# A change to a kernel

A Trainium2 kernel in raw Bass. Each change is traced through the code before it is run; then its result is given, and at the end why.

## The inputs

From the reference program:

~~~python
kernel_name = 'mk_early_fusion_d1_tok_img768_r4_15b259'
~~~

The reference program's inputs, by name, type and shape:

~~~text
x: float32 [32, 224, 224, 3]
txt: float32 [32, 77, 192]
L0_tok_W: float32 [192, 768]
L0_tok_b: float32 [192]
L0_tok_cls_token: float32 [1, 1, 192]
L0_tok_pos_embed: float32 [1, 197, 192]
L0_attn_Wq: float32 [192, 192]
L0_attn_bq: float32 [192]
L0_attn_Wk: float32 [192, 192]
L0_attn_bk: float32 [192]
L0_attn_Wv: float32 [192, 192]
L0_attn_bv: float32 [192]
L0_attn_Wo: float32 [192, 192]
L0_attn_bo: float32 [192]
L0_ffn_Wsc: float32 [192, 4]
L0_ffn_bsc: float32 [4]
L0_ffn_W1c: float32 [4, 192, 768]
L0_ffn_b1c: float32 [4, 768]
L0_ffn_W2c: float32 [4, 768, 192]
L0_ffn_b2c: float32 [4, 192]
L0_ffn_Wsu: float32 [192, 4]
L0_ffn_bsu: float32 [4]
L0_ffn_W1u: float32 [4, 192, 768]
L0_ffn_b1u: float32 [4, 768]
L0_ffn_W2u: float32 [4, 768, 192]
L0_ffn_b2u: float32 [4, 192]
~~~

## The kernel

This version passes the check below. Parts that the changes do not touch are left out, as marked.

~~~python
from contextlib import ExitStack
import numpy as np
import concourse.bass as bass
from concourse import mybir
F32 = mybir.dt.float32
BF16 = mybir.dt.bfloat16
F32R = mybir.dt.float32r
U32 = mybir.dt.uint32
ALU = mybir.AluOpType
ACT = mybir.ActivationFunctionType
AX = mybir.AxisListType
P = 128
B = 32
D = 192
NPATCH, NTXT = 196, 77
S = 1 + NPATCH + NTXT
HEADS, HD = 12, 16
JG, GH, SLOT = 3, 4, 32
# ... lines 19 to 21 left out
TL = S - 2 * P
NG = B // 4
KC = 96
EC = 6
EPS = 1e-5
DV = D + 8
BIG = -1e30
SCALE = 0.25
NE = 8
# ... lines 31 to 37 left out
ROWS = 256
# ... lines 39 to 41 left out
DEPTH = 4
TILES = -(-(CT + UT) // DEPTH) * DEPTH
RN = CT * ROWS
# ... lines 45 to 49 left out
RW = RC + 2
GROUP = 3
EARLY = -(-(N - 2 * (N // NG) - NX * (ROWS - 1)) // ROWS)
NOWHERE = 2.0 ** 14
AWAY = 2.0 ** 17
KTH = CT
CONSTS = dict(valid=COLS, ids=COLS, away=COLS, seg=NX * COLS, seg9=NX * UNIT, seg96=NX * FLAT, quarter=4, rank=NX, base=2 * NX,
              kth=KTH, tile=TILES, rows=TILES, lane=1, one=2 * NX)
# ... lines 58 to 65 stand in the diff
HURRIED = {"8": LAST + 7, "9": LAST + 8, "10": LAST + 8, "11": LAST + 9, "12": LAST + 9}
FINAL = {LAST + 7: [use for use in STEADY if use[0] not in ("ATt", "WO", "WOt")] + [("ATt", "8"), ("WO", 4), ("WOt", "8")],
         LAST + 8: [("RK", "12")]}
def item(lag, t):
    if isinstance(lag, str):
        if HURRIED.get(lag) == t:
            return NG - 1
        g, rest = divmod(t - int(lag), 4)
        return g if rest == 0 and 0 <= g < NG - (lag in HURRIED) else None
# ... lines 75 to 78 left out
        for use, lag in FINAL.get(t, uses) if uses is STEADY else uses:
# ... lines 80 to 82 left out
GEN, RND = ordinals(STEADY), ordinals(ROUNDS)
# ... lines 84 to 87 left out
        self.new, self.pre, self.mid, self.at, self.fin, self.end = (item(k, t) for k in range(6))
        self.hurried = t >= LAST + 7
        self.tail = {k: item(str(k), t) for k in (0, 1, 7, 8, 9, 10, 11, 12)}
# ... lines 91 to 93 left out
        self.c, at = {}, 0
# ... lines 95 to 97 left out
        self.before = sb("before", [P, P])
        self.ones = sb("ones", [P, P])
        self.ident = sb("ident", [P, P])
# ... lines 101 to 136 left out
    at = slice(lo - start, hi - start)
# ... lines 138 to 173 left out
        at = GROUP * part + k
# ... lines 175 to 183 left out
def attention(nc, block, sem, H, A, K, rows_d, sorted_d, list_d, out):
    ctx = ExitStack()
    with ctx:
        def sb(name, shape, dt=F32):
            return ctx.enter_context(nc.sbuf_tensor(name, shape, dt))
        def ps(name, shape, dt=F32):
            return ctx.enter_context(nc.psum_tensor(name, shape, dt))
        def sems(name, n):
# ... lines 192 to 200 stand in the diff
        base = sb("base", [P, 2, D])
        w_emb = sb("w_emb", [P, EC, D])
        w_qkv = sb("w_qkv", [P, 2, 3 * D + NE])
        w_o = sb("w_o", [P, 2, DV])
        w_oT = sb("w_oT", [KC, 2, 2 * KC + 1])
        w_r = sb("w_r", [P, 3, NE])
# ... lines 207 to 210 left out
        xT = [sb(f"xT{i}", [P, EC, NPATCH + 1]) for i in range(2)]
# ... lines 212 to 218 left out
        ropeA = sb("ropeA", [P, 2, 2 * D])
        ropeB = sb("ropeB", [P, 2, 2 * D])
# ... lines 221 to 228 stand in the diff
        rec = sb("rec", [P, 3, HEADS])
        att = sb("att", [P, 2, D])
        biasb = att
# ... lines 232 to 236 left out
        ropeAt = sb("ropeAt", [P, 2 * D])
        ropeBt = sb("ropeBt", [P, 2 * D])
# ... lines 239 to 241 left out
        slots = sb("slots", [P, 3])
        low, keep, unit = (slots[:, i:i + 1] for i in range(3))
        Vt = [[sb(f"Vt{i}_{k}", [P, HEADS, HD + 1]) for k in range(4)] for i in range(2)]
# ... lines 245 to 257 left out
        R = ps("round_banks", [P, 4, 512])
# ... lines 259 to 265 left out
        tail_in = sems("tail_in", 4)
# ... lines 267 to 273 stand in the diff
        rstd_ready = sems("rstd_ready", 4)
# ... lines 275 to 278 left out
        rr_ready, rrt_ready = sem("rr_ready"), sem("rrt_ready")
# ... lines 280 to 282 left out
        nmax_ready = sem("nmax_ready")
        mrow_in = [sems(f"mrow{j}_in", 2) for j in range(JG)]
# ... lines 285 to 289 left out
        nobody_set, padded = sem("nobody_set"), sem("padded")
# ... lines 291 to 297 stand in the diff
        LN1, LN2, LN1T, LN2T = range(4)
# ... lines 299 to 302 left out
        def lanes(b):
            return slice(SLOT * (b % 4), SLOT * (b % 4) + TL)
        def tok(k):
            return slice(k * P, (k + 1) * P)
# ... lines 307 to 312 left out
        def _(sp):
            def load_x(b):
                sp.dma_start(xT[b % 2][:], A["xT"][b]).then_inc(x_in[b % 2], 16)
            def load_txt(b):
                sp.dma_start(h[b % 8][IMG1:P, 1, :], A["txt"][b, 0:TXT1, :]).then_inc(txt_in[b % 4], 16)
            def load_tail(g):
                for k in range(4):
                    sp.dma_start(ht[g % 4][lanes(k), :], A["txt"][4 * g + k, TXT1:NTXT, :]).then_inc(tail_in[g % 4], 16)
            for t in map(Turn, range(TURNS)):
# ... lines 322 to 365 left out
                if t.tail[9] is not None:
# ... lines 367 to 369 left out
                    sp.wait_ge(g_emptied[bank("WOt", g)], nth("WOt", g))
# ... lines 371 to 373 left out
                if t.end is not None:
# ... lines 375 to 377 left out
                    sp.wait_ge(g_emptied[bank("WO", b)], nth("WO", b))
# ... lines 379 to 382 left out
                if t.mid is not None:
                    b = t.mid
                    sp.wait_ge(g_emptied[bank("MT", b)], nth("MT", b))
                    for w in range(2):
                        q, m = HX[b % 3][HD + w:P:SLOT, 1].bitcast(F32), mT[:, w, :].bitcast(F32)
                        sp.dma_start(q[:, 0, 0:2 * P], m[0:GH, :]).then_inc(mrow_in[0][b % 2], 16)
                        sp.dma_start(q[:, 0:JG, 2 * P:S],
                                     m[HEADS:, 0:JG * SLOT].rearrange("i (j r) -> i j r", r=SLOT)[:, :, 0:TL]).then_inc(mrow_in[0][b % 2], 16)
                    for j in range(1, JG):
                        for w in range(2):
                            q, m = HX[b % 3][HD + w:P:SLOT, 1].bitcast(F32), mT[:, w, :].bitcast(F32)
                            sp.dma_start(q[:, j, 0:2 * P], m[GH * j:GH * j + GH, :]).then_inc(mrow_in[j][b % 2], 16)
# ... lines 395 to 401 left out
            sp.wait_ge(tails_out, 192 * NG)
            sp.wait_ge(padded, 16 * (1 + NX + 2))
            sp.wait_ge(pos_ready, NG + 2)
            sp.sem_inc(H.left, 1)
        @block.tensor
        def _(pe):
# ... lines 408 to 412 left out
            def filled(use, i, mm):
                mm.then_inc(g_filled[bank(use, i)], 1)
            def have(use, i):
                pe.wait_ge(g_emptied[bank(use, i)], nth(use, i))
            def fill_round(use, i):
                if RND[use, i]:
# ... lines 419 to 426 stand in the diff
                g = fill(f"E{k}", b)
                cols, m = (slice(0, P), P) if k == 0 else (slice(P, NPATCH + 1), IMG1)
                for c in range(EC):
                    mm = pe.matmul(g[0:m, 0:D], xT[b % 2][:, c, cols], w_emb[:, c, :], start=(c == 0), stop=(c == EC - 1))
                filled(f"E{k}", b, mm)
            def turn_tokens(use, i, src, tiles):
                g = fill(use, i)
                for c in range(2):
                    for k in range(tiles):
                        x = src[:, k, c * KC:(c + 1) * KC] if tiles > 1 else src[:, c * KC:(c + 1) * KC]
                        mm = pe.transpose(g[0:KC, (c * tiles + k) * P:(c * tiles + k + 1) * P], x, ident[:])
# ... lines 438 to 443 left out
            def project_out(b):
                have("AT", b)
                g = fill("WO", b)
                for k in range(2):
                    o = g[:, k * DV:(k + 1) * DV]
                    pe.matmul(o, attT[:, 0, tok(k)], w_o[0:KC + 1, 0, :], start=True, stop=False)
                    mm = pe.matmul(o, attT[0:KC, 1, tok(k)], w_o[0:KC, 1, :], start=False, stop=True)
                filled("WO", b, mm)
            def sum_router():
                for c in range(2):
                    mm = pe.matmul(R[0:KC, 0, 0:NE], K.ones[0:KC, 0:KC], w_r[0:KC, c, :], start=(c == 0), stop=(c == 1))
                mm.then_inc(summed, 1)
            def fold_router():
                pe.wait_ge(centred, 2)
                for c, cols in enumerate((slice(0, KC + 1), slice(KC + 1, 2 * KC + 1))):
                    for k in range(2):
                        mm = pe.matmul(R[0:cols.stop - cols.start, 1, c * NE:(c + 1) * NE], w_oT[:, k, cols], w_rc[:, k, :],
                                       start=(k == 0), stop=(k == 1), skip_group_check=True)
                mm.then_inc(folded, 1)
            def turn_heads(use, i, src, tiles, groups):
                g = fill(use, i)
                for n, j in enumerate(groups):
                    for k in range(tiles):
                        x = src[:, k] if tiles > 1 else src[:]
                        mm = pe.transpose(g[:, (n * tiles + k) * P:(n * tiles + k + 1) * P],
                                          x[:, j * GH:(j + 1) * GH, :].rearrange("p h d -> p (h d)"), ident[:])
                filled(use, i, mm)
            def maxs(b, j):
                fill_round(f"M{j}", b)
                hi, lo = HX[b % 3][:, 0], HX[b % 3][:, 1]
                for k, at in ((1, P), (0, 0)):
                    keys = slice(0, (k + 1) * P)
                    for q, x, n, first in ((hi, lo, SLOT, True), (lo, hi, HD, False)):
                        for i in range(GH):
                            rows = slice(SLOT * i, SLOT * i + n)
                            mm = pe.matmul(R[:, i, at:at + (k + 1) * P], q[rows, j, tok(k)], x[rows, JG + j, keys],
                                           start=first, stop=not first, skip_group_check=True)
                mm.then_inc(r_filled, 1)
            def maxs_tail(b):
# ... lines 483 to 487 left out
                for j in range(JG):
                    for i in range(GH):
                        rows = slice(SLOT * i, SLOT * (i + 1))
                        mm = pe.matmul(R[SLOT * j:SLOT * j + TL, i, 0:S], Qt[b // 4 % 2][rows, j, b % 4, :], lo[rows, JG + j, 0:S],
                                       start=False, stop=True, skip_group_check=True)
                mm.then_inc(r_filled, 1)
            def scores(b, j):
# ... lines 495 to 497 left out
                for klo, qlo, n, at in ((0, 0, S, 0), (P, P, S - P, S), (2 * P - o, 2 * P, TL, 2 * S - P)):
                    m = min(P, KW - klo)
                    for x, q, deep, first in ((lo, hi, SLOT, True), (hi, lo, HD + 2, False)):
                        for i in range(GH):
                            rows = slice(SLOT * i, SLOT * i + deep)
                            mm = pe.matmul(R[0:m, i, at:at + n], x[rows, JG + j, klo:klo + m], q[rows, j, qlo:qlo + n],
                                           start=first, stop=not first, skip_group_check=True)
                mm.then_inc(r_filled, 1)
            def values(b, j):
# ... lines 507 to 509 left out
                for k, (lo, n, at) in enumerate(((0, S, 0), (P, S - P, S), (2 * P, TL, 2 * S - P))):
                    for i in range(GH):
                        v = V[b % 4][:, k, GH * j + i, :] if k < 2 else Vt[b // 4 % 2][b % 4][:, GH * j + i, :]
                        mm = pe.matmul(g[SLOT * i:SLOT * i + HD + 1, lo:S], v, pt[:, i, at:at + n], start=(k == 0), stop=(k == 2),
                                       tile_position=(0, SLOT * i), skip_group_check=True)
                filled(f"PV{j}", b, mm)
            def rank(u):
                pe.wait_ge(oh_ready, u + 1)
                g, n = fill("RK", u), NX * UNIT
                mine = K.OH[:, 0, :, u * UNIT:(u + 1) * UNIT]
                pe.matmul(g[:, 0:n], K.before[:], mine, start=True, stop=True)
                filled("RK", u, pe.matmul(g[:, n:2 * n], K.ones[:], mine, start=True, stop=True))
            def turn_values(use, i, src, cols):
                g = fill(use, i)
                for j in range(JG):
                    mm = pe.transpose(g[:, j * P:(j + 1) * P], src[:, j, cols], ident[:])
                filled(use, i, mm)
            for t in map(Turn, range(TURNS)):
# ... lines 528 to 568 left out
                if t.tail[1] is not None:
                    g = t.tail[1]
                    pe.wait_ge(rrt_ready, g + 1)
# ... lines 572 to 577 left out
                if t.tail[0] is not None:
                    if t.t == 0:
                        pe.wait_ge(consts_in, 16 * len(loads))
# ... lines 581 to 592 left out
                if t.at is not None:
                    have("V0", t.at)
                    have("V1", t.at)
                    have("Vt", t.at // 4)
                    values(t.at, 0)
                if t.fin is not None:
                    have("UT0", t.fin)
                    have("UT1", t.fin)
                    turn_tokens("AT", t.fin, att, 2)
# ... lines 602 to 609 stand in the diff
                if t.pre is not None:
                    pe.wait_ge(rr_ready, 2 * t.pre + 2)
                    turn_heads("KQ0", t.pre, rr, 2, (0, 1))
                    turn_heads("KQ1", t.pre, rr, 2, (2, 3))
                if t.mid is not None:
# ... lines 615 to 621 stand in the diff
                if t.tail[0] is not None:
                    project("Vt", t.tail[0], xntT, w_qkv, 0, slice(2 * D, 3 * D + NE))
                if t.pre is not None:
                    turn_heads("KQ2", t.pre, rr, 2, (4, 5))
                if t.fin is not None:
                    project_out(t.fin)
# ... lines 628 to 633 stand in the diff
            act.wait_ge(consts_set, n_set)
            def take(use, i):
# ... lines 636 to 639 left out
            def copy_tokens(use, i, dst, tiles):
                g = take(use, i)
                emptied(use, i, act.activation(dst[0:KC, :, :], g[0:KC, 0:2 * tiles * P].rearrange("p (c t) -> p c t", c=2), ACT.Copy))
            def copy_values(use, i, k):
                g = take(use, i)
                if k == 0:
                    act.wait_ge(std_ready, i + 1)
# ... lines 647 to 652 stand in the diff
            def attended(b, j):
                g = take(f"PV{j}", b)
                emptied(f"PV{j}", b, act.activation(Usb[b % 2][:, j, :], g[:, 0:S], ACT.Copy))
            def copy_heads(b, c):
                g = take(f"KQ{c}", b)[:].rearrange("p (j t) -> p j t", j=2)
                for lo, hi in ((0, 1), (1, 2)) if c == 1 else ((0, 2),):
                    dst, src = HX[b % 3][:, 0, 2 * c + lo:2 * c + hi, 0:2 * P], g[:, lo:hi, :]
                    if 2 * c + lo < JG:
                        ins = act.activation(dst, src, ACT.Copy)
                    else:
# ... lines 663 to 668 stand in the diff
                if t.tail[11] is not None:
                    act.wait_ge(z_ready, t.tail[11] + 1)
                    act.activation(ez[:], z[:], ACT.Exp).then_inc(e_ready, 1)
                if t.pre is not None:
# ... lines 673 to 683 stand in the diff
                        act.wait_ge(tails_copied, 4 * g)
                    src = take("KQt0", g)[:].rearrange("p (j q t) -> p j q t", q=4, t=SLOT)[:, :, :, 0:TL]
                    act.activation(HXt[:, 0, 0:JG], src[:, 0:JG], ACT.Copy)
                    act.activation(HXt[:, 0, JG:4], src[:, JG:4], ACT.Identity, scale=keep, bias=unit).then_inc(tails_rounded, 1)
                    act.activation(Qt[g % 2][:], src[:, 0:JG], ACT.Copy).then_inc(tails_rounded, 1)
# ... lines 689 to 692 left out
                if t.tail[8] is not None and not t.hurried:
                    if t.tail[8]:
                        act.wait_ge(g_filled[bank("WOt", t.tail[8] - 1)], nth("WOt", t.tail[8] - 1))
# ... lines 696 to 701 left out
                if t.fin is not None:
                    if t.fin:
                        act.wait_ge(g_filled[bank("WO", t.fin - 1)], nth("WO", t.fin - 1))
                    copy_tokens("AT", t.fin, attT, 2)
                if t.hurried and t.tail[8] is not None:
                    act.wait_ge(g_filled[bank("WOt", t.tail[8] - 1)], nth("WOt", t.tail[8] - 1))
# ... lines 708 to 711 left out
                if t.mid is not None:
                    if t.mid:
                        for j in range(JG):
                            act.wait_ge(mrow_in[j][(t.mid - 1) % 2], (64 if j == 0 else 32) * ((t.mid - 1) // 2 + 1))
                    g = take("MT", t.mid)
                    act.activation(mT[:, 0, :], g[0:HEADS + GH, 0:2 * P], ACT.Copy).then_inc(m_rounded, 1)
                if t.at is not None:
                    weights(t.at, 2)
                if t.tail[0] is not None:
# ... lines 721 to 723 left out
                    act.activation(by_token[:, UNIT * g + UNIT - 1, :], src[:, D:DV], ACT.Copy, scale=stdt[:]).then_inc(scores_in, 1)
# ... lines 725 to 731 left out
        def _(pool):
            for x in (nm, *ht):
                pool.memset(x[:], 0.0).then_inc(zeroed, 1)
            for x in HX:
                pool.memset(x[:, :, JG:2 * JG, S:KW].bitcast(F32), 0.0).then_inc(zeroed, 1)
# ... lines 737 to 756 left out
            def root_stdt(g):
                if g:
                    pool.wait_ge(g_emptied[bank("Vt", g - 1)], nth("Vt", g - 1))
                pool.wait_ge(rstd_ready[LN1T], g + 1)
                pool.tensor_tensor(stdt[:], veps[:, LN1T, 0:1], rstd[:, LN1T, 0:1], ALU.mult).then_inc(stdt_ready, 1)
            def causal(b, j):
                x, o = PT[(JG * b + j) % 2], SLOT * (b % 4)
                pool.wait_ge(exps, JG * b + j + 1)
                for at in (0, S):
# ... lines 766 to 771 stand in the diff
                    pool.wait_ge(g_filled[bank("KQ2", b - 1)], nth("KQ2", b - 1))
# ... lines 773 to 780 left out
            for t in map(Turn, range(TURNS)):
# ... lines 782 to 789 left out
                if t.end is not None:
# ... lines 791 to 796 stand in the diff
                send(t.t, 1)
# ... lines 798 to 803 stand in the diff
                if t.at is not None:
                    causal(t.at, 1)
                if t.pre is not None:
                    rope_add(t.pre, 1)
                    b = t.pre
                    if t.tail[1] is not None:
# ... lines 810 to 815 stand in the diff
                if t.tail[0] is not None:
                    g = t.tail[0]
                    pool.wait_ge(g_emptied[bank("QKt", g)], nth("QKt", g))
                    if g:
                        pool.wait_ge(g_filled[bank("KQt1", g - 1)], nth("KQt1", g - 1))
                    pool.tensor_tensor(rrt[:, :, 0:HD], ropeAt[:].rearrange("p (h d) -> p h d", d=HD),
                                       ropeBt[:].rearrange("p (h d) -> p h d", d=HD), ALU.add).then_inc(rrt_added, 1)
                    pool.wait_ge(rrt_added, g + 1)
                    pool.tensor_copy(rrt[:, :, HD:SLOT], rrt[:, :, 0:HD]).then_inc(rrt_ready, 1)
# ... lines 825 to 835 left out
        def _(dve):
            for x in V:
                dve.memset(x[:], 1.0).then_inc(consts_set, 1)
            for i in range(2):
                for k in range(4):
                    dve.memset(Vt[i][k][:], 0.0).then_inc(vt_zeroed, 1)
# ... lines 842 to 847 left out
            dve.tensor_tensor(base[:], base[:], biasb[:], ALU.add).then_inc(base_set, 1)
            dve.tensor_copy(identb[:], ident[:]).then_inc(consts_set, 1)
            dve.wait_ge(consts_in, 16 * len(loads))
            dve.tensor_copy(tmask[:], tmask_f[:]).then_inc(consts_set, 1)
# ... lines 852 to 857 left out
            dve.memset(R[:, :, 3 * P:512], 0.0).then_inc(consts_set, 1)
            dve.wait_ge(base_set, 1)
            dve.wait_ge(vt_zeroed, 8)
            for i in range(2):
                for k in range(4):
                    dve.memset(Vt[i][k][lanes(k), :, HD:HD + 1], 1.0).then_inc(consts_set, 1)
            dve.wait_ge(consts_set, n_set)
            def take(use, i):
                dve.wait_ge(g_filled[bank(use, i)], nth(use, i))
# ... lines 867 to 886 stand in the diff
                g = take(f"KQ{c}", b)[:].rearrange("p (j t) -> p j t", j=2)
                dve.wait_ge(heads_rounded, JG * b + c + 1)
                js = slice(2 * c, 2 * c + 2)
# ... lines 890 to 912 left out
            def finish_scores(x, by):
# ... lines 914 to 916 left out
                dve.scalar_tensor_tensor(x, x, by, w_r[:, 2, :], ALU.mult, ALU.add).then_inc(scores_done, 1)
# ... lines 918 to 925 left out
            def rotate(use, i, k, a, b):
                g = take(use, i)
                pair = lambda x: x.rearrange("p (m two) -> p m two", two=2)
                dve.tensor_tensor(a, g[:, 0:2 * D], cosw[:, k, :], ALU.mult)
                emptied(use, i, dve.tensor_tensor(pair(b), pair(g[:, 0:2 * D])[:, :, ::-1], pair(sinw[:, k, :]), ALU.mult))
# ... lines 931 to 966 left out
            def position(u):
                pmax, mine, n = K.pmax[:, cols(u), :], K.OH[:, 0, :, cols(u)], NX * UNIT
                over_c = lambda x: bc(x.rearrange("p (e a) -> p e a", a=1), per_unit)
                dve.wait_ge(oh_ready, u + 1)
                dve.tensor_tensor(K.key[:, :, cols(u)], mine, bc(pmax[:, :, 0].rearrange("p (a c) -> p a c", a=1), per_unit), ALU.mult)
                then(dve.reciprocal(mx[:], pmax))
                dve.tensor_tensor(K.meta[:, :, cols(u), 0].rearrange("p s c -> p c s"), pmax, mx[:], ALU.mult)
                g = take("RK", u)
                then(dve.tensor_tensor_scan(flat(run_[:]), C["seg9"], g[:, n:2 * n], 0.0, ALU.mult, ALU.add))
                then(dve.tensor_tensor(flat(rk[:]), flat(run_[:]), g[:, n:2 * n], ALU.subtract))
                emptied("RK", u, dve.tensor_tensor(flat(rk[:]), flat(rk[:]), g[:, 0:n], ALU.add))
                dve.wait_ge(g_emptied[bank("RK", u)], nth("RK", u))
                then(dve.tensor_tensor(rk[:], rk[:], over_c(K.cnt[:]), ALU.add))
                then(dve.tensor_tensor(rk[:], rk[:], mine, ALU.mult))
                then(dve.tensor_tensor(K.cnt[:], K.cnt[:], run_[:, :, UNIT - 1], ALU.add))
                then(dve.tensor_reduce(posf[:], rk[:].rearrange("p e c -> p c e"), AX.X, ALU.add))
                dve.tensor_tensor(K.pos[:, 0, cols(u)], posf[:], C["away"][:, cols(u)], ALU.add).then_inc(pos_ready, 1)
            def pads():
                for half in range(2):
                    dve.tensor_scalar(K.padpos[:, half, :], K.cnt[:], float(half * P), C["lane"], ALU.add, ALU.add).then_inc(pos_ready, 1)
            def early_tiles():
                then(dve.tensor_tensor(K.counts[:, 0:NX], K.cnt[:], C["base"][:, 0:NX], ALU.subtract))
                then(dve.tensor_scalar(K.counts[:, 0:NX], K.counts[:, 0:NX], float(1 - ROWS), None, ALU.add))
                count_tiles(dve, K, then, NX)
                dve.tensor_scalar(K.skip[:, 0:NX], K.nt[:, 0:NX], -float(ROWS), float(RN), ALU.mult, ALU.add)
                dve.memset(K.used[:], 0.0)
                then(dve.tensor_tensor_scan(K.first[:, 0:NX], C["one"][:, 0:NX], K.nt[:, 0:NX], 0.0, ALU.mult, ALU.add))
                place_tiles(dve, K, then, NX, 0, EARLY, K.past[:], K.past[:], K.tex[:], 0)
                then(dve.tensor_scalar(K.first[:, 0:NX], K.first[:, 0:NX], float(EARLY), None, ALU.min))
                dve.tensor_copy(K.used[:, 0:1], K.first[:, 0:1])
                then(dve.tensor_tensor(K.used[:, 1:NX], K.first[:, 1:NX], K.first[:, 0:NX - 1], ALU.subtract))
            for t in map(Turn, range(TURNS)):
                if t.t == 0:
                    aggr(LN1T, 1, norm_tail(0))
                if t.t == 0:
                    dve.wait_ge(summed, 1)
                    for c in range(2):
                        dve.scalar_tensor_tensor(w_rc[:, c, :], R[0:KC, 0, 0:NE], -1.0 / D, w_r[0:KC, c, :], ALU.mult, ALU.add).then_inc(centred, 1)
                    dve.wait_ge(centred, 2)
                    dve.tensor_copy(w_qkv[0:KC, :, 3 * D:3 * D + NE], w_rc[:]).then_inc(centred, 1)
                if t.t == 2:
                    dve.wait_ge(later_in, 16 * len(later))
                    dve.wait_ge(folded, 1)
                    for c in range(2):
                        dve.tensor_copy(w_o[0:KC + 1 - c, c, D:DV], R[0:KC + 1 - c, 1, c * NE:(c + 1) * NE]).then_inc(router_set, 1)
                    for kind in range(2):
                        dve.tensor_copy(K.meta[:, kind, :, 1], C["ids"]).then_inc(late_set, 1)
                    dve.tensor_copy(K.cnt[:], C["base"][:, 0:NX]).then_inc(late_set, 1)
                    dve.wait_ge(late_set, n_late)
                if t.end is not None:
# ... lines 1017 to 1022 left out
                    emptied("WO", b, dve.tensor_tensor(x, o[:, :, 0:D], x, ALU.add))
                if t.tail[9] is not None:
                    g = take("WOt", t.tail[9])
                    x = ht[t.tail[9] % 4]
# ... lines 1027 to 1034 stand in the diff
                    stats(LN2, 0, h[b % 8][:, 0, :])
                    aggr(LN2, 2, stats(LN2, 1, h[b % 8][:, 1, :]))
                if t.tail[9] is not None:
                    g = t.tail[9]
                    dve.wait_ge(g_emptied[bank("WOt", g)], nth("WOt", g))
# ... lines 1040 to 1042 left out
                if t.end is not None:
# ... lines 1044 to 1046 left out
                    dve.wait_ge(rstd_ready[LN2], b + 1)
                    for k in range(2):
# ... lines 1049 to 1054 stand in the diff
                        dve.wait_ge(rows_out[b % 2], stored(b - 8))
                    g = take("E0", b)
# ... lines 1057 to 1068 stand in the diff
                        dve.wait_ge(g_filled[bank("AT", b - 1)], nth("AT", b - 1))
                    for k in range(2):
                        divide(f"UT{k}", b, k, att[:, k, :])
                if t.pre is not None:
                    if t.pre:
                        dve.wait_ge(rr_ready, 2 * t.pre)
# ... lines 1075 to 1082 stand in the diff
                    emptied("E1", b, dve.tensor_tensor(h[b % 8][0:IMG1, 1, :], g[0:IMG1, 0:D], base[0:IMG1, 1, :], ALU.add))
                    dve.wait_ge(txt_in[b % 4], 16 * (b // 4 + 1))
# ... lines 1085 to 1093 left out
                if t.mid is not None:
                    b = t.mid
# ... lines 1096 to 1105 stand in the diff
                    if t.tail[7]:
                        dve.wait_ge(g_filled[bank("ATt", t.tail[7] - 1)], nth("ATt", t.tail[7] - 1))
                    divide("UTt", t.tail[7], 2, attt[:])
                if t.tail[10] is not None:
                    dve.wait_ge(scores_done, finished)
# ... lines 1111 to 1118 stand in the diff
                if t.mid is not None:
                    g = take("MT", t.mid)
                    dve.wait_ge(m_rounded, t.mid + 1)
                    emptied("MT", t.mid, dve.tensor_tensor(mT[:, 1, :], g[0:HEADS + GH, 0:2 * P], mT[:, 0, :].bitcast(F32), ALU.subtract))
                if t.new is not None:
                    b = t.new
                    if t.pre is not None:
                        dve.wait_ge(g_filled[bank("X", t.pre)], nth("X", t.pre))
# ... lines 1127 to 1147 stand in the diff
        self.number = self.n if isinstance(quad, int) else None
        self.opens = self.number is None or self.number == 0
        self.closes = self.number is None or self.number == STATIC - 1
    def before(self, k):
# ... lines 1152 to 1179 left out
def tiles(eng, body, load_last, finish):
# ... lines 1181 to 1183 left out
    last = load_last(eng)
# ... lines 1185 to 1191 left out
def experts(nc, block, sem, H, A, K, rows_d, sorted_d, list_d, out):
    ctx = ExitStack()
    with ctx:
        def sb(name, shape, dt=F32):
            return ctx.enter_context(nc.sbuf_tensor(name, shape, dt))
# ... lines 1197 to 1201 left out
        T = sb("T", [P, NX])
# ... lines 1203 to 1232 left out
        X = [sb(f"X{i}", [P, 2, RW]) for i in range(DEPTH)]
        late = [sb(f"late_X{i}", [P, 2, RW]) for i in range(DEPTH)]
        base = [sb(f"base_rows{i}", [P, 2, D]) for i in range(DEPTH)]
# ... lines 1236 to 1463 left out
        def _(pe):
            def turn(t):
# ... lines 1466 to 1472 left out
                for k in range(2):
                    pe.transpose(xt_ps[:, k * P:(k + 1) * P], x[:, k, 0:P], eye[:])
                    mm = pe.transpose(xt_ps[:, ROWS + k * P:ROWS + (k + 1) * P], x[:, k, D - P:D], eye[:])
                mm.then_inc(xt_filled, 1)
            def up(t):
                for f in range(FC):
# ... lines 1479 to 1487 left out
                    for k, (w, cols, x) in enumerate(products):
                        mm = pe.matmul(h_ps[f % 3][:, 0:ROWS], w[t.par][:, cols], x, start=(k == 0), stop=(k == len(products) - 1))
                    mm.then_inc(h_filled, 1)
            def down(t, k):
# ... lines 1492 to 1496 left out
                for f in range(FC):
                    mm = pe.matmul(y_ps[t.par][:, k * D:(k + 1) * D], Gl[t.par][:, f, k * P:(k + 1) * P],
# ... lines 1499 to 1680 left out
                done(dve.tensor_tensor(rk[:], rk[:], by_e(C["base"][:, NX:2 * NX]), ALU.add))
# ... lines 1682 to 1687 left out
                done(dve.tensor_tensor(counts[:, 0:NX], K.cnt[:], C["base"][:, 0:NX], ALU.subtract))
# ... lines 1689 to 1745 left out
def build(nc, A, out):
    ctx = ExitStack()
    with ctx:
        K = Routed(lambda name, shape, dt=F32: ctx.enter_context(nc.sbuf_tensor(name, shape, dt)))
        sem = lambda name: ctx.enter_context(nc.semaphore(name))
        H = Handed(sem)
        rows_d = nc.dram_tensor("rows_d", [B, S, RC], F32).ap()
        sorted_d = nc.dram_tensor("sorted_d", [NX * RN + ROWS, RW], F32).ap()
        list_d = nc.dram_tensor("list_d", [ROWS + NX * RN, 2], F32).ap()
        block = ctx.enter_context(nc.Block())
# ... lines 1756 to 1762 stand in the diff
    x = a["x"].reshape(B, side, pp, side, pp, 3).transpose(0, 5, 2, 4, 1, 3).reshape(B, EC, P, NPATCH)
    xT = np.zeros((B, P, EC, NPATCH + 1), np.float32)
    xT[:, :, :, 1:] = x.transpose(0, 2, 1, 3)
# ... lines 1766 to 1772 stand in the diff
    o["slots"] = np.concatenate([np.where(first, -1.0, 0.0), np.where(sums, 0.0, 1.0), np.where(sums, 1.0, 0.0)], 1).astype(np.float32)
    inv = (1.0 / np.float32(10000.0) ** (np.arange(D // 2, dtype=np.float32) * np.float32(2.0) / np.float32(D))).astype(np.float32)
    ang = (np.concatenate([np.arange(2 * P), 2 * P + np.arange(P) % SLOT]).astype(np.float32)[:, None] * inv[None, :]).astype(np.float32)
    cos = np.repeat(np.cos(ang).astype(np.float32), 2, 1)
    sin = np.repeat(np.sin(ang).astype(np.float32), 2, 1) * np.tile(np.float32([-1, 1]), D // 2)
    tiles = lambda t: np.ascontiguousarray(np.tile(t, (1, 2)).reshape(3, P, 2 * D).transpose(1, 0, 2)).astype(np.float32)
    o["cosw"], o["sinw"] = tiles(cos), tiles(sin)
    pos = np.zeros((2 * P, D), np.float32)
# ... lines 1781 to 1795 left out
    w_r, b_r = (np.concatenate([a[f"L0_ffn_{x}{k}"] for k in "cu"], -1) for x in ("Ws", "bs"))
# ... lines 1797 to 1800 left out
    u, at = col // UNIT, col % UNIT
    tail = at == UNIT - 1
    valid = ~tail | (lane % SLOT < TL)
    ids = np.where(tail, (4 * u + lane // SLOT) * S + 2 * P + lane % SLOT, (4 * u + at // 2) * S + at % 2 * P + lane)
    c = dict(valid=valid, ids=np.where(valid, ids, 0), away=np.where(valid, 0.0, AWAY), seg=np.tile(col > 0, (P, NX)),
             seg9=np.tile(np.arange(UNIT) > 0, (P, NX)), seg96=np.tile(np.arange(FLAT) > 0, (P, NX)),
             quarter=lane // SLOT == np.arange(4)[None, :], rank=np.tile(NX - np.arange(NX), (P, 1)),
             base=np.tile(np.concatenate([RN * np.arange(NX), ROWS + RN * np.arange(NX)]), (P, 1)), kth=np.tile(ROWS * np.arange(KTH), (P, 1)),
# ... lines 1809 to 1833 left out
~~~

## The check

Each version is built for the chip and then run in the instruction-level simulator with its race detector on. The run must end, and the outputs must be finite and agree with the reference within bounds. A version can fail by a data race, a semaphore race, a deadlock, NaN or inf, wrong values, a read of memory that it has not written, or a refusal by the build. The simulator fills memory that was never written with NaN and refuses most reads of bytes that still belong to an earlier tile.

## Change 1, to the kernel above

~~~diff
--- before.py
+++ after.py
@@ -58,8 +58,8 @@
 CWIDTH = sum(CONSTS.values())
 STEADY = [("PV1", 4), ("PV2", 4), ("X", 1), ("E0", 0), ("V0", 1), ("V1", 1), ("QK0", 1), ("UT0", 4), ("UT1", 4), ("QK1", 1),
           ("KQt0", "1"), ("KQt1", "1"), ("E1", 0), ("XTt", "0"), ("ATt", "8"), ("UTt", "7"), ("PV0", 3),
-          ("AT", 4), ("RK", "12"), ("QKt", "0"), ("KQ0", 1), ("KQ1", 1), ("MT", 2), ("Vt", "0"), ("KQ2", 1), ("WO", 4),
-          ("WOt", "8")]
+          ("AT", 4), ("QKt", "0"), ("KQ0", 1), ("KQ1", 1), ("MT", 2), ("Vt", "0"), ("KQ2", 1), ("WO", 4),
+          ("WOt", "8"), ("RK", "12")]
 ROUNDS = [("M0", 2), ("S0", 3), ("M1", 2), ("S1", 3), ("M2", 2), ("T", 2), ("S2", 3)]
 TURNS = 4 * (NG - 1) + 12 + 1
 LAST = 4 * (NG - 1)
@@ -192,9 +192,8 @@
             return [sem(f"{name}{i}") for i in range(n)]
         ident, by_token, C = K.ident, K.by_token, K.c
         identb = sb("identb", [P, P], BF16)
-        masks = sb("masks_f", [P, P])
         tmask_f = sb("tmask_f", [P, TL])
-        capped = sb("capped", [P, GH, 2, P])
+        capped = sb("capped", [P, GH, 3 * P])
         tmask = sb("tmask", [P, TL], BF16)
         cosw = sb("cosw", [P, 3, 2 * D])
         sinw = sb("sinw", [P, 3, 2 * D])
@@ -221,8 +220,7 @@
         rr = sb("rr", [P, 2, 2 * HEADS, SLOT])
         HX = [sb(f"HX{i}", [P, 2, 2 * JG, KW], F32R) for i in range(3)]
         V = [sb(f"V{i}", [P, 2, HEADS, HD + 1]) for i in range(4)]
-        nm = sb("nm", [P, 2, HEADS + GH])
-        nm1 = sb("nm1", [P, HEADS])
+        nm = sb("nm", [P, 3, HEADS + GH])
         mT = sb("mT", [HEADS + GH, 2, 2 * P], F32R)
         PT = [sb(f"PT{i}", [P, GH, 438]) for i in range(2)]
         Usb = [sb(f"Usb{i}", [P, JG, S]) for i in range(2)]
@@ -267,7 +265,7 @@
         g_filled = sems("g_filled", 4)
         g_emptied = sems("g_emptied", 4)
         r_filled, r_emptied = sem("r_filled"), sem("r_emptied")
-        capped_set, capped_read = sem("capped_set"), sem("capped_read")
+        copied_apart, capped_set, capped_read = sem("copied_apart"), sem("capped_set"), sem("capped_read")
         steps = sem("steps")
         var_ready = sems("var_ready", 4)
         veps_ready = sems("veps_ready", 4)
@@ -291,7 +289,7 @@
         z_ready, e_ready, oh_ready, pos_ready = sem("z_ready"), sem("e_ready"), sem("oh_ready"), H.pos_ready
         stage_set, pad_set = sem("stage_set"), sem("pad_set")
         first = ((w_emb, "w_emb"), (base, "base"), (biasb, "biasb"), (ident, "ident"))
-        loads = ((w_r, "w_r"), (w_oT, "w_oT"), (w_qkv, "w_qkv"), (cosw, "cosw"), (sinw, "sinw"), (masks, "masks"), (tmask_f, "tmask"), (slots, "slots"))
+        loads = ((w_r, "w_r"), (w_oT, "w_oT"), (w_qkv, "w_qkv"), (cosw, "cosw"), (sinw, "sinw"), (tmask_f, "tmask"), (slots, "slots"))
         later = ((w_o, "w_o"), (K.before, "before"), (K.consts, "rconsts"))
         n_set = 4 + 4 + 2 + 2 + 8 + 2
         n_late = 3
@@ -419,8 +417,10 @@
                     last, b = RORDER[RND[use, i] - 1]
                     if last[0] == "S":
                         pe.wait_ge(exps, JG * b + int(last[1]) + 1)
+                    elif last[0] == "M":
+                        pe.wait_ge(copied_apart, JG * b + int(last[1]) + 1)
                     else:
-                        pe.wait_ge(r_emptied, 4 * b + 1 + ("M0", "M1", "M2", "T").index(last))
+                        pe.wait_ge(r_emptied, b + 1)
             def embed(b, k):
                 if k == 0:
                     pe.wait_ge(x_in[b % 2], 16 * (b // 2 + 1))
@@ -602,8 +602,6 @@
                 if t.hurried and t.tail[8] is not None:
                     have("UTt", t.tail[8])
                     turn_tokens("ATt", t.tail[8], attt, 1)
-                if t.tail[12] is not None and not t.hurried:
-                    rank(t.tail[12])
                 if t.tail[0] is not None:
                     have("XTt", t.tail[0])
                     project("QKt", t.tail[0], xntT, w_qkv, 0, slice(0, 2 * D))
@@ -615,7 +613,7 @@
                     pe.wait_ge(nmax_ready, t.mid + 1)
                     g = fill("MT", t.mid)
                     for k in range(2):
-                        mm = pe.transpose(g[0:HEADS + GH, tok(k)], nm[:, k, :], ident[:])
+                        mm = pe.transpose(g[0:HEADS + GH, tok(k)], nm[:, 2 * k, :], ident[:])
                     filled("MT", t.mid, mm)
                 if t.at is not None:
                     scores(t.at, 2)
@@ -628,6 +626,8 @@
                 if t.tail[8] is not None:
                     have("ATt", t.tail[8])
                     project("WOt", t.tail[8], atttT, w_o, 0, slice(0, DV))
+                if t.tail[12] is not None and not t.hurried:
+                    rank(t.tail[12])
         @block.scalar
         def _(act):
             act = nc.scalar
@@ -647,6 +647,11 @@
                 col = UNIT * (i // 4) + 2 * (i % 4) + k
                 act.activation(by_token[:, col, :], g[:, D:DV], ACT.Copy, scale=std[:, i % 2, k:k + 1]).then_inc(scores_in, 1)
                 emptied(use, i, act.activation(V[i % 4][:, k, :, 0:HD], g[:, 0:D].rearrange("p (h d) -> p h d", d=HD), ACT.Copy))
+            def copy_apart(b, j):
+                if j or b:
+                    act.wait_ge(capped_read, JG * b + j)
+                act.wait_ge(r_filled, RND[f"M{j}", b] + 1)
+                act.activation(capped[:], R[:, :, 0:3 * P], ACT.Copy).then_inc(copied_apart, 1)
             def weights(b, j):
                 act.wait_ge(r_filled, RND[f"S{j}", b] + 1)
                 act.activation(PT[(JG * b + j) % 2][:], R[:, :, 0:438], ACT.Exp, scale=SCALE).then_inc(exps, 1)
@@ -663,6 +668,8 @@
                         ins = act.activation(dst, src, ACT.Identity, scale=keep, bias=unit)
                 ins.then_inc(heads_rounded, 1)
             for t in map(Turn, range(TURNS)):
+                if t.mid is not None:
+                    copy_apart(t.mid, 0)
                 if t.fin is not None:
                     attended(t.fin, 1)
                     attended(t.fin, 2)
@@ -673,11 +680,15 @@
                     copy_tokens("X", t.pre, xnT, 2)
                 if t.at is not None:
                     weights(t.at, 0)
+                if t.mid is not None:
+                    copy_apart(t.mid, 1)
                 if t.pre is not None:
                     copy_values("V0", t.pre, 0)
                     copy_values("V1", t.pre, 1)
                 if t.at is not None:
                     weights(t.at, 1)
+                if t.mid is not None:
+                    copy_apart(t.mid, 2)
                 if t.tail[1] is not None:
                     g = t.tail[1]
                     if g:
@@ -766,6 +777,11 @@
                     pool.affine_select(x[:, :, at:at + P], x[:, :, at:at + P], [[0, GH], [1, P]], ALU.is_ge, 0.0, base=0, channel_multiplier=-1)
                 pool.affine_select(x[:, :, 2 * S - P:438], x[:, :, 2 * S - P:438], [[0, GH], [1, TL]], ALU.is_ge, 0.0, base=o,
                                    channel_multiplier=-1).then_inc(masked, 1)
+            def cap(b, j):
+                pool.wait_ge(copied_apart, JG * b + j + 1)
+                for at in (0, 2 * P):
+                    x = capped[:, :, at:at + P]
+                    pool.affine_select(x, x, [[0, GH], [-1, P]], ALU.is_ge, BIG, base=0, channel_multiplier=1).then_inc(capped_set, 1)
             def rope_add(b, k):
                 pool.wait_ge(g_emptied[bank(f"QK{k}", b)], nth(f"QK{k}", b))
                 if b and k == 0:
@@ -791,6 +807,8 @@
                     root(LN2, t.end, 2)
                 if t.tail[9] is not None:
                     root(LN2T, t.tail[9], 1)
+                if t.mid is not None:
+                    cap(t.mid, 0)
                 send(t.t, 0)
                 if t.at is not None:
                     causal(t.at, 0)
@@ -798,6 +816,8 @@
                 if t.t == 0:
                     root(LN1T, 0, 1)
                     root_stdt(0)
+                if t.mid is not None:
+                    cap(t.mid, 1)
                 if t.pre is not None:
                     rope_add(t.pre, 0)
                 send(t.t, 2)
@@ -810,6 +830,8 @@
                         pool.wait_ge(g_emptied[bank("KQt0", t.tail[1])], nth("KQt0", t.tail[1]))
                         pool.wait_ge(g_emptied[bank("KQt1", t.tail[1])], nth("KQt1", t.tail[1]))
                     pool.tensor_copy(HX[b % 3][:, :, :, 2 * P:S], HXt[:, :, :, b % 4, :].bitcast(F32)).then_inc(tails_copied, 1)
+                if t.mid is not None:
+                    cap(t.mid, 2)
                 if t.new is not None:
                     root(LN1, t.new, 2)
                     root_std(t.new)
@@ -867,20 +889,14 @@
                 return G[bank(use, i)]
             def emptied(use, i, ins):
                 ins.then_inc(g_emptied[bank(use, i)], 1)
-            def reduce_max(b, j):
-                dve.wait_ge(r_filled, RND[f"M{j}", b] + 1)
+            def in_slots(j):
+                return slice(GH * j, GH * j + GH)
+            def reduce_capped(b, j):
                 if j == 0 and b:
                     dve.wait_ge(g_filled[bank("MT", b - 1)], nth("MT", b - 1))
-                x = nm[:, :, 0:HEADS].rearrange("p k (j h) -> p h k j", h=GH)[:, :, :, j]
-                x1 = nm1[:].rearrange("p (j h) -> p h j", h=GH)[:, :, j]
-                blocks = R[:, :, 0:3 * P].rearrange("p h (r k) -> p h r k", k=P)
-                if j or b:
-                    dve.wait_ge(capped_read, JG * b + j)
-                dve.tensor_tensor(capped[:], blocks[:, :, 0:3:2, :],
-                                  masks[:].rearrange("p (a b k) -> p a b k", a=1, b=1).broadcast_to([P, GH, 2, P]), ALU.add).then_inc(capped_set, 1)
-                dve.tensor_reduce(x1, blocks[:, :, 1, :], AX.X, ALU.max, negate=True).then_inc(r_emptied, 1)
-                dve.wait_ge(capped_set, JG * b + j + 1)
-                dve.tensor_reduce(x, capped[:], AX.X, ALU.max, negate=True).then_inc(capped_read, 1)
+                dve.wait_ge(capped_set, 2 * (JG * b + j + 1))
+                dve.tensor_reduce(nm[:, :, in_slots(j)].rearrange("p r h -> p h r"), capped[:].rearrange("p h (r k) -> p h r k", k=P),
+                                  AX.X, ALU.max, negate=True).then_inc(capped_read, 1)
             def rest(dst, hi, g):
                 return dve.scalar_tensor_tensor(dst, hi.bitcast(F32), low, g, ALU.mult, ALU.add)
             def rest_heads(b, c):
@@ -1027,8 +1043,6 @@
                     dve.wait_ge(scores_in, 9 * t.tail[9] + 1)
                     add_scores(by_token[:, UNIT * t.tail[9] + UNIT - 1, :], g[:, D:DV])
                     emptied("WOt", t.tail[9], dve.tensor_tensor(x[:], g[:, 0:D], x[:], ALU.add))
-                if t.mid is not None:
-                    reduce_max(t.mid, 0)
                 if t.end is not None:
                     b = t.end
                     dve.wait_ge(g_emptied[bank("WO", b)], nth("WO", b))
@@ -1049,6 +1063,8 @@
                         finish_scores(by_token[:, col_of(b) + k, :], rstd[:, LN2, k:k + 1])
                     scale(LN2, 0, xn2[b % 2][:, 0, :], h[b % 8][:, 0, :])
                     scale(LN2, 1, xn2[b % 2][:, 1, :], h[b % 8][:, 1, :]).then_inc(xn2_ready, 1)
+                if t.mid is not None:
+                    reduce_capped(t.mid, 0)
                 if t.new is not None:
                     b = t.new
                     if b >= 8:
@@ -1057,12 +1073,12 @@
                     emptied("E0", b, dve.tensor_tensor(h[b % 8][:, 0, :], g[:, 0:D], base[:, 0, :], ALU.add))
                     dve.wait_ge(g_emptied[bank("E0", b)], nth("E0", b))
                     stats(LN1, 0, h[b % 8][:, 0, :])
-                if t.mid is not None:
-                    reduce_max(t.mid, 1)
                 if t.pre is not None:
                     if t.pre:
                         dve.wait_ge(rr_ready, 2 * t.pre - 1)
                     rotate("QK0", t.pre, 0, ropeA[:, 0, :], ropeB[:, 0, :])
+                if t.mid is not None:
+                    reduce_capped(t.mid, 1)
                 if t.fin is not None:
                     b = t.fin
                     if b:
@@ -1075,8 +1091,6 @@
                     rotate("QK1", t.pre, 1, ropeA[:, 1, :], ropeB[:, 1, :])
                 if t.tail[1] is not None:
                     rest_tails(t.tail[1])
-                if t.mid is not None:
-                    reduce_max(t.mid, 2)
                 if t.new is not None:
                     b = t.new
                     g = take("E1", b)
@@ -1096,10 +1110,15 @@
                     dve.wait_ge(r_filled, RND["T", b] + 1)
                     rows = slice(0, JG * SLOT)
                     dve.tensor_reduce(nm[rows, 0, HEADS:], R[rows, :, 0:S], AX.X, ALU.max, negate=True).then_inc(r_emptied, 1)
-                    x = nm[:, 1, 0:HEADS]
-                    dve.wait_ge(r_emptied, 4 * b + 3)
+                    reduce_capped(b, 2)
                     dve.wait_ge(capped_read, JG * b + JG)
-                    dve.tensor_tensor(x, nm1[:], x, ALU.min).then_inc(nmax_ready, 1)
+                    x = nm[:, 2, 0:HEADS]
+                    dve.tensor_tensor(x, nm[:, 1, 0:HEADS], x, ALU.min).then_inc(nmax_ready, 1)
+                if t.tail[0] is not None:
+                    g = t.tail[0]
+                    if g:
+                        dve.wait_ge(rrt_ready, g)
+                    rotate("QKt", g, 2, ropeAt[:], ropeBt[:])
                 if t.hurried and t.tail[12] == NG - 2:
                     position(t.tail[12])
                 if t.tail[7] is not None:
@@ -1111,8 +1130,6 @@
                     soften(t.tail[10])
                 if t.tail[11] is not None:
                     choose(t.tail[11])
-                if t.tail[12] is not None and not (t.hurried and t.tail[12] == NG - 2):
-                    position(t.tail[12])
                 if t.pre is not None:
                     rest_heads(t.pre, 0)
                     rest_heads(t.pre, 1)
@@ -1127,21 +1144,18 @@
                     dve.wait_ge(rstd_ready[LN1], b + 1)
                     scale(LN1, 0, xn[:, 0, :], h[b % 8][:, 0, :])
                     scale(LN1, 1, xn[:, 1, :], h[b % 8][:, 1, :]).then_inc(xn_ready, 1)
-                if t.tail[12] == NG - 1:
-                    pads()
-                if t.t == 4 * (NG - 3) + 13:
-                    early_tiles()
-                if t.tail[0] is not None:
-                    g = t.tail[0]
-                    if g:
-                        dve.wait_ge(rrt_ready, g)
-                    rotate("QKt", g, 2, ropeAt[:], ropeBt[:])
                 g = (t.t + 1) // 4
                 if t.t % 4 == 3 and g < NG:
                     aggr(LN1T, 1, norm_tail(g))
                     scale_tail(g)
                 if t.pre is not None:
                     rest_heads(t.pre, 2)
+                if t.tail[12] is not None and not (t.hurried and t.tail[12] == NG - 2):
+                    position(t.tail[12])
+                if t.tail[12] == NG - 1:
+                    pads()
+                if t.t == 4 * (NG - 3) + 13:
+                    early_tiles()
 class Tile:
     def __init__(self, quad, i):
         self.quad, self.i, self.n, self.par = quad, i, quad * DEPTH + i, i % 2
@@ -1756,7 +1770,7 @@
         attention(nc, block, sem, H, A, K, rows_d, sorted_d, list_d, out)
         experts(nc, block, sem, H, A, K, rows_d, sorted_d, list_d, out)
     return nc
-IN_NAMES = ["xT", "txt", "ident", "masks", "tmask", "slots", "cosw", "sinw", "base", "biasb", "w_emb", "w_qkv", "w_o", "w_oT", "w_r", "rconsts", "before", "experts"]
+IN_NAMES = ["xT", "txt", "ident", "tmask", "slots", "cosw", "sinw", "base", "biasb", "w_emb", "w_qkv", "w_o", "w_oT", "w_r", "rconsts", "before", "experts"]
 def layout(I):
     a = {k: np.asarray(v) for k, v in I.items()}
     side, pp = 14, 16
@@ -1766,7 +1780,6 @@
     o = {"xT": xT, "txt": a["txt"]}
     o["ident"] = np.eye(P, dtype=np.float32)
     i = np.arange(P)
-    o["masks"] = np.where(i[None, :] > i[:, None], BIG, 0.0).astype(np.float32)
     o["tmask"] = np.where(i[None, :TL] > i[:, None] % SLOT, BIG, 0.0).astype(np.float32)
     row = i[:, None] % SLOT
     first, sums = row < HD, (row >= HD) & (row < HD + 2)
~~~

### Trace

1. Hunks in order.
- STEADY moves ("RK","12") from after AT to the end. This shifts G bank ordinals.
- `masks` is dropped, and `capped` becomes [P, GH, 3P].
- `nm` gains a third row and `nm1` goes.
- Semaphore `copied_apart` is added, and `loads` loses one entry.
- `fill_round` waits `copied_apart` after an M round and `r_emptied` b+1 after T.
- `rank` goes to the end of the PE turn, and MT transposes `nm[:, 2*k, :]`.
- ACT gets `copy_apart` three times a turn, and Pool gets `cap` three times.
- DVE gets `reduce_capped`, and the T block is rewritten.
- DVE rotates QKt earlier. `position`, `pads` and `early_tiles` move to the turn's end.
- The host array and the name `masks` go.

2. RK order. PE now issues AT, QKt, KQ0, KQ1, MT, Vt, KQ2, WO, WOt, RK, which matches STEADY. RK falls at t = 12, 16, ..., 32 (g = 0..5), all below LAST+7 = 35. At t=36 FINAL[LAST+8] holds only RK (g=6), and at 37 HURRIED gives g=7. At 35, (35-12) mod 4 is 3, so the moved entry adds nothing to FINAL[LAST+7]. The order agrees for every printed issue. The hurried `rank` lies in left-out lines and is the only G use in those turns.

3. Does the ring of four G banks lock? From t=12 to 28 RK needs Vt emptied (ACT). After RK come PV1, PV2, X and E0, which wait for KQ2, WO, WOt and RK. KQ2 is emptied by `rest_heads(t.pre, 2)`, printed before `position`. WO and WOt are emptied at the start of the next DVE turn. RK is emptied in `position`, which needs RK filled and `oh_ready` from an earlier choose. PE reaches RK after MT's bank is emptied for WOt and KQ1's for WO, both earlier on DVE. There is no cycle on these lines.

4. QKt on DVE. `rotate("QKt", ...)` now sits between the mid block and `rest_heads`. PE fills QKt after AT. At t=16 the fourth use back is XTt (ACT), and at t=4, without ATt, it is E1 (DVE, earlier in the turn). PE waits UT0/UT1 emptied before AT, and those divides stand before. At t=0, QKt needs XTt and hence the scaled tail 0. From the mid block on, no printed DVE line makes it, and the passing text of that region shows none either. It must therefore lie in lines before mid, still ahead of the rotate. `rrt_ready >= g` guards ropeAt and ropeBt. From t=4 on Vt's bank is QKt's, now freed sooner.

5. R rounds. Full turn: M0, S0, M1, S1, M2, T, S2.
- S0 waits copied_apart 3b+1, where b is the mid item.
- M1 waits exps of S0, S1 waits 3b+2, and M2 waits exps of S1.
- T waits 3b+3, S2 waits r_emptied b+1, and the next M0 waits exps of S2.

At t=2 (no `at`): M0, M1 (waits 1), M2 (2), T (3). At t=3, M0 follows T and waits r_emptied 1. Only the T reduce increments `r_emptied` now, so b+1 is exact. After t=33 the S rounds follow S rounds. ACT is the sole R reader for M and S and DVE for T, so no two engines meet in a bank.

6. `capped` hand-over. ACT writes after `capped_read >= 3b+j`. Pool waits copied_apart 3b+j+1 and increments twice. DVE waits 2(3b+j+1), reads, and increments `capped_read`. For b=0, j=0 the ACT wait is absent and nothing was there before. For b=1, j=0 it waits 3, the count after (0,2). For b=31, j=2 DVE waits 192 and leaves 96. The unmasked middle block reaches DVE from ACT through Pool's wait. Pool's two selects touch columns 0:128 and 256:384, disjoint, and a Pool core works on its own partitions. The Trainium skill forbids GpSimd PSUM; `capped` is SBUF, and ACT reads PSUM legally.

7. Values. M writes query tile 0 at columns 0:128 and tile 1 at 128:384 with keys 0..255. Blocks 0 and 2 are diagonal. `[[0, GH], [-1, P]]`, multiplier 1, is_ge keeps k <= p, the complement of the old mask `i[None] > i[:, None]`. The fill BIG never wins, since k=p stays. Input [P,4,3,128] reduces to [P,4,3], stored as nm[p, r, 4j+h], the same head order as the old `(j h)` view. With negation, min of rows 1 and 2 lands in row 2. PE transposes rows 0 and 2, where row 0 carries the T columns. Row 2's columns HEADS: come from Pool's memset of all of `nm`.

8. Ordering on nm. The Trainium skill warns that two DVE ops need a semaphore for read-after-write. `dve.wait_ge(capped_read, JG*b + JG)` covers all three reduces before the min reads. Does the T reduce complete before `nmax_ready`? The old wait 4b+3 did not cover it either, so that alone settles nothing. The T reduce is now followed by `reduce_capped(b, 2)`, whose completion is waited for, and the Trainium skill describes the VectorE queue as strict FIFO with a drain after each op. The next item's first reduce waits for MT of b-1, closing the overwrite.

9. Circular waits from the new chain. ACT `copy_apart(mid,0)` waits M0 and last turn's read. DVE's LN2 needs `root(LN2)`, issued by Pool before `cap(mid,0)`. `cap(mid,1)` follows causal(at,0), which needs S0, released by ACT's first copy. `rope_add(pre,0)` comes after cap 1 and needs rotate QK0, which DVE issues before `reduce_capped(mid,1)`. `rope_add(pre,1)` before cap 2 needs rotate QK1, before `reduce_capped(b,2)`. The HX tail copy needs KQt emptied, and DVE does `rest_tails` before mid. ACT's KQt0 copy follows copy_apart 2, which needs M2 and no cap of the same round. On DVE, root LN1 after cap 2 is wanted only by the later LN1 scale. All close.

10. Two places rest on left-out lines. One is PE's placing of M0 and M1 among PV1, PV2, V0 and V1, which matters because ACT now blocks on M rounds before emptying those. The other is whether any `send` waits for a position made in the same turn, since DVE's reduces now depend on caps behind `send`. No printed line shows a fault in either.

11. `position`, `pads`, `early_tiles`. Order is kept: at 37 position(7) then pads; at 33 early_tiles after position(5) at 32. The case g=6 at 36 is run once by the hurried branch and excluded from the later one. Their DVE-made inputs are guarded by `then` and `oh_ready`, the RK bank by `take`.

12. Space and names. `capped` grows by 2048 bytes, `nm` by 64; `masks` frees 512 and `nm1` 48, net 1552. The total cannot be formed. The `loads` waits use `len(loads)`. No printed use of masks or nm1 remains, and one more semaphore is added.

13. Weighing. No fault is certain or visible. The riskiest new access is Pool's in-place select on `capped` between ACT and DVE, closed by `capped_set` at 2(3b+j+1) and `capped_read` at 3b+j. The residual risk is a deadlock through the unseen PE order or `send`. The forecast is a pass.

Verdict before the run: it passes the check (chance of passing: 80 in 100).

### Result

The version passed the check. It also gave the right result on a Trainium2 chip.

## Why change 1 passed

A near version failed with a data race:

~~~text
PsumBankConflict: PSUM bank conflict (core 0): Activation READ(round_banks) and the earlier DVE READ(round_banks) both use PSUM bank 0, partitions 0-31, and nothing orders them: the earlier instruction is DVE instruction #70 and engine Activation is only synchronized with DVE instructions through #66.
Prior Instruction I-14043 : DVE TensorReduce wait:S[r_filled]>=1 out=[dt.float32@nm1_set:[[12, 128], [1, 4]]] in=[dt.float32@round_banks_set+128:[[2048, 128], [512, 4], [1, 128]]] op=AluOpType.max axis=AxisListType.X negate=True  update:S[r_emptied]++1
[cut]
~~~

From that version to this one (the hunks that bear on the fault; 6 others are left out):

~~~diff
--- before.py
+++ after.py
@@ -419,8 +418,8 @@
                     if last[0] == "S":
                         pe.wait_ge(exps, JG * b + int(last[1]) + 1)
+                    elif last[0] == "M":
+                        pe.wait_ge(copied_apart, JG * b + int(last[1]) + 1)
                     else:
-                        pe.wait_ge(r_emptied, 4 * b + 1 + ("M0", "M1", "M2", "T").index(last))
-                        if last != "T":
-                            pe.wait_ge(copied_apart, JG * b + int(last[1]) + 1)
+                        pe.wait_ge(r_emptied, b + 1)
             def embed(b, k):
                 if k == 0:
@@ -653,6 +652,5 @@
                     act.wait_ge(capped_read, JG * b + j)
                 act.wait_ge(r_filled, RND[f"M{j}", b] + 1)
-                blocks = R[:, :, 0:3 * P].rearrange("p h (r k) -> p h r k", k=P)
-                act.activation(capped[:], blocks[:, :, 0:3:2, :], ACT.Copy).then_inc(copied_apart, 1)
+                act.activation(capped[:], R[:, :, 0:3 * P], ACT.Copy).then_inc(copied_apart, 1)
             def weights(b, j):
                 act.wait_ge(r_filled, RND[f"S{j}", b] + 1)
@@ -893,12 +892,10 @@
             def in_slots(j):
                 return slice(GH * j, GH * j + GH)
-            def reduce_middle(b, j):
-                dve.wait_ge(r_filled, RND[f"M{j}", b] + 1)
-                dve.tensor_reduce(nm1[:, in_slots(j)], R[:, :, P:2 * P], AX.X, ALU.max, negate=True).then_inc(r_emptied, 1)
             def reduce_capped(b, j):
                 if j == 0 and b:
                     dve.wait_ge(g_filled[bank("MT", b - 1)], nth("MT", b - 1))
-                dve.wait_ge(capped_set, JG * b + j + 1)
-                dve.tensor_reduce(nm[:, :, in_slots(j)].rearrange("p k h -> p h k"), capped[:], AX.X, ALU.max, negate=True).then_inc(capped_read, 1)
+                dve.wait_ge(capped_set, 2 * (JG * b + j + 1))
+                dve.tensor_reduce(nm[:, :, in_slots(j)].rearrange("p r h -> p h r"), capped[:].rearrange("p h (r k) -> p h r k", k=P),
+                                  AX.X, ALU.max, negate=True).then_inc(capped_read, 1)
             def rest(dst, hi, g):
                 return dve.scalar_tensor_tensor(dst, hi.bitcast(F32), low, g, ALU.mult, ALU.add)
@@ -1047,6 +1044,4 @@
                     add_scores(by_token[:, UNIT * t.tail[9] + UNIT - 1, :], g[:, D:DV])
                     emptied("WOt", t.tail[9], dve.tensor_tensor(x[:], g[:, 0:D], x[:], ALU.add))
-                if t.mid is not None:
-                    reduce_middle(t.mid, 0)
                 if t.end is not None:
                     b = t.end
@@ -1077,11 +1074,10 @@
                     dve.wait_ge(g_emptied[bank("E0", b)], nth("E0", b))
                     stats(LN1, 0, h[b % 8][:, 0, :])
-                if t.mid is not None:
-                    reduce_capped(t.mid, 0)
-                    reduce_middle(t.mid, 1)
                 if t.pre is not None:
                     if t.pre:
                         dve.wait_ge(rr_ready, 2 * t.pre - 1)
                     rotate("QK0", t.pre, 0, ropeA[:, 0, :], ropeB[:, 0, :])
+                if t.mid is not None:
+                    reduce_capped(t.mid, 1)
                 if t.fin is not None:
                     b = t.fin
@@ -1096,7 +1092,4 @@
                 if t.tail[1] is not None:
                     rest_tails(t.tail[1])
-                if t.mid is not None:
-                    reduce_capped(t.mid, 1)
-                    reduce_middle(t.mid, 2)
                 if t.new is not None:
                     b = t.new
~~~

The easiest place to break is the reading of `round_banks` after an M round, because `r_filled` could release two engines at once.

Here ACT alone reads the round: `act.activation(capped[:], R[:, :, 0:3 * P], ACT.Copy).then_inc(copied_apart, 1)`. All three blocks then reach DVE through SBUF, behind Pool's selects and `dve.wait_ge(capped_set, 2 * (JG * b + j + 1))`. PE refills only after `pe.wait_ge(copied_apart, JG * b + int(last[1]) + 1)`. DVE's T read is fenced by `pe.wait_ge(r_emptied, b + 1)` before S2.

The near version left the middle block to DVE in `reduce_middle`, reading `R[:, :, P:2 * P]` into `nm1`, while ACT copied blocks 0 and 2. Both waited for the M round's `r_filled`; ACT's other wait, on `capped_read`, covered only the round before. The message names the DVE TensorReduce with `wait:S[r_filled]>=1` and output `nm1`, against an Activation read in bank 0, partitions 0-31; that read is likely `copy_apart(0, 0)`, as the message is cut. Refilling waited for both engines, but nothing ordered the two reads.

The rule comes from the message and agrees with the Trainium skill's PSUM page: two engines may not access one bank and quadrant together, reads against reads included, even at different columns. The old kernel had DVE as the only reader of M rounds.

The trace in hindsight. The forecast was right. Step 5 decided it, with "ACT is the sole R reader for M and S and DVE for T", and step 6 closed the way through `capped`.

Recounted: waits of 1, 2 and 3 at t=2, 192 and 96 for the last item, RK at 12 to 32 then 36 and 37, and 1552 bytes net all hold.

Step 5 did not treat DVE's router reads of `R` at `t.t == 0` and `t.t == 2`; the PE wait between them and M0 is not printed. Step 4 (tail 0) and step 10 (PE placement, `send`) rested on left-out lines. The simulator pass settles that these cause no failure there; the chip run separately gave the right result.

To carry over. When a PSUM read moves to another engine, list every engine that reads the same bank and quadrant after one fill semaphore, and require an ordering between them even if all only read and their columns differ.
